# A change to a kernel

A Trainium2 kernel in raw Bass. Each change is traced through the code before it is run; then its result is given, and at the end why.

## The inputs

From the reference program:

~~~python
kernel_name = 'mk_gnn_preln_d2_gnn_r8_42a9e3'
~~~

The reference program's inputs, by name, type and shape:

~~~text
x: float32 [6250, 128]
src: int32 [106250]
dst: int32 [106250]
edge_attr_64: float32 [106250, 64]
edge_weight: float32 [106250]
L0_gnn_W: float32 [128, 128]
L0_gnn_b_lin: float32 [128]
L0_gnn_alpha: float32 [1, 4, 64]
L0_gnn_bias: float32 [128]
L1_gnn_We1: float32 [64, 128]
L1_gnn_be1: float32 [128]
L1_gnn_We2: float32 [128, 128]
L1_gnn_be2: float32 [128]
L1_gnn_Wt: float32 [1, 128]
L1_gnn_bt: float32 [128]
L1_gnn_Wn1: float32 [256, 128]
L1_gnn_bn1: float32 [128]
L1_gnn_Wn2: float32 [128, 128]
L1_gnn_bn2: float32 [128]
~~~

## The kernel

This version passes the check below. Parts that the changes do not touch are left out, as marked.

~~~python
from contextlib import ExitStack
import concourse.bass as bass
from concourse import mybir
from concourse.alu_op_type import AluOpType as ALU
P = 128
N = 6250
E = 106250
CH = 128
EC = 64
HEADS = 4
HC = CH // HEADS
SH = 2
# ... lines 13 to 19 left out
TG = 4
# ... lines 21 to 36 left out
SPAN_SIZES = [HALF] + [RG] * (ROUNDS - 1) + [HALF]
SPANS = [(sum(SPAN_SIZES[:r]), z) for r, z in enumerate(SPAN_SIZES)]
TURNS = len(SPANS)
# ... lines 40 to 45 left out
LINE_TILES = [g * TG for g in range(20, SPANS[TURNS - 1][0], 14)]
# ... lines 47 to 56 left out
ACT_TILES0 = [SPANS[r][0] * TG + 1 for r in range(ACT_TURNS + 2, TURNS, ACT_TURNS)]
# ... lines 58 to 65 left out
LAST, CLOSE = TURNS - 1, TURNS - 2
STAGES = [0, SPANS[LAST][0] - FIRST_END, PARTS]
assert STAGES == [0, 9, 13] and SPANS[CLOSE][1] == RG
# ... lines 69 to 74 left out
def gnn_layers(nc, a, out, table1, table2, table3):
# ... lines 76 to 80 left out
    with ctx:
# ... lines 82 to 88 left out
        bank = [pair[n // 2][:, n % 2, :] for n in range(4)] + [b[:, :] for b in upper]
        both_sums = [pair[n][:, :, :] for n in range(2)]
        row_sums = [bank[0], bank[2]]
# ... lines 92 to 98 left out
        ident = sb("ident", [P, P])
# ... lines 100 to 113 left out
        with ExitStack() as st:
# ... lines 115 to 150 left out
            sizes = sorted({z for _, z in SPANS})
# ... lines 152 to 195 left out
            def converted(r):
                last = (SPANS[r][0] + SPANS[r][1]) * TG
# ... lines 198 to 205 left out
            oh0, scaled0, agg0, acc0 = (sem(n) for n in ("oh0", "scaled0", "agg0", "acc0"))
# ... lines 207 to 246 left out
            def tiles(r):
                return SPANS[r][1] * TG
# ... lines 249 to 252 left out
            def groups(r):
                return range(SPANS[r][0], SPANS[r][0] + SPANS[r][1])
# ... lines 255 to 265 left out
            def ring_parts(r):
                n, end = SPANS[r][0] * TG, (SPANS[r][0] + SPANS[r][1]) * TG
# ... lines 268 to 326 left out
            def first_gpsimd(gp):
# ... lines 328 to 330 left out
                gp.memset(ident[:, :], 0.0).then_inc(sel_done, 1)
                gp.wait_ge(sel_done, 1)
                gp.affine_select(out=ident[:, :], in_=ident[:, :], compare_op=ALU.not_equal, fill=1.0, base=0,
# ... lines 334 to 394 left out
            def first_vector(dve):
# ... lines 396 to 475 left out
                def keep_row_penalties(r):
                    dve.wait_ge(pen_turned, r + 1)
                    note(dve.tensor_copy(data_cols(pens[SPANS[r][1]][:, :, :], r), turned_cols(0, r)))
# ... lines 479 to 485 left out
                def scan_row_ends(r):
                    z, step = SPANS[r][1], pitch(r)
# ... lines 488 to 496 left out
                    if r + 1 < TURNS:
                        note(dve.tensor_copy(edge_of[SPANS[r + 1][1]][:, 0, 0::pitch(r + 1)], runs[z][:, 0, tiles(r)::step]))
# ... lines 499 to 517 left out
                def add(n, v):
                    if n:
                        dve.wait_ge(acc0, n)
                    dve.tensor_tensor(acc2[:, :, ds(v, P)], acc2[:, :, ds(v, P)], both_sums[n // TG % 2][:, :, n % TG * P:(n % TG + 1) * P],
                                      ALU.add).then_inc(acc0, 1)
# ... lines 523 to 590 left out
                for r in range(1, LAST):
# ... lines 592 to 606 left out
                    dve.wait_ge(acc0, (span[-1] + 1) * TG)
# ... lines 608 to 611 left out
                logits_at, ends_at, carries_at, _ = parts_after(LAST)
                for k, g in enumerate(groups(CLOSE)):
# ... lines 614 to 628 left out
                g1 = SPANS[LAST][0]
# ... lines 630 to 633 left out
                dve.wait_ge(acc0, g1 * TG)
# ... lines 635 to 671 left out
                scaled_sums(11)
                mix(11)
                scaled_sums(12)
                mix(12)
                dve.wait_ge(count_kept, 2)
            def first_tensor(pe):
                pe.wait_ge(w_in, 16)
                pe.wait_ge(sel_done, 3)
                pe.transpose(bank[7][:, 0:P], w0[:, :], ident[:, :]).then_inc(w_t, 1)
                pe.wait_ge(w_tc, 1)
                pe.wait_ge(alpha_in, 16 * HEADS)
                pe.matmul(bank[7][:, P:P + HEADS], w0_t[:, :], alpha_bd[:, :], start=True, stop=True)
                pe.wait_ge(blin_done, 1)
                pe.matmul(bank[7][:, P + 8:P + 8 + HEADS], blin_rep[:, :], alpha_bd[:, :], start=True, stop=True).then_inc(wa_done, 1)
                def turn(w):
                    pe.wait_ge(normed_in, ahead(w + 1))
                    if w >= 2:
                        pe.wait_ge(copied, w - 1)
                    for j in range(size(w)):
                        last = pe.transpose(row_sums[w % 2][:, j * P:(j + 1) * P], normed[:, w % 2, j, :], ident[:, :])
                    last.then_inc(turned, 1)
                def project(w):
                    if w == 0:
                        pe.wait_ge(wa_copied, 2)
                    pe.wait_ge(copied, w + 1)
                    if w >= 3:
                        pe.wait_ge(rows_done, w - 2)
                    for j in range(size(w)):
                        last = pe.matmul(product(w)[:, j, :], feats_t[:, w % 2, j * P:(j + 1) * P], w0_ext[:, 0:width(w)], start=True, stop=True)
                    last.then_inc(projected, 1)
                for s in range(WORK + 1):
                    if s < WORK:
                        turn(s)
                    if s >= 1:
                        project(s - 1)
                def turn_own(w):
                    if w == 0:
                        pe.wait_ge(logits_in, UNITS_A)
                        pe.wait_ge(copied, WORK)
                    if w >= 2:
                        pe.wait_ge(own_in, w - 1)
                    for j in range(size(w)):
                        last = pe.transpose(row_sums[w % 2][:, j * P:(j + 1) * P], feat[:, starts(w) + j, 0:CH], ident[:, :])
                    last.then_inc(own_t, 1)
                for w in range(UNITS_A):
                    turn_own(w)
                pe.wait_ge(set_done, 5 + 2 * SH + 3 * len(sizes))
                def turn_penalties(r):
                    n, step = lines(r), SH * pitch(r)
                    pe.wait_ge(pen_ready, r + 1)
                    for way in range(2):
                        last = pe.transpose(bank[5][0:1, way * step:way * step + n], row_pen[0:n, way:way + 1], ident[0:n, 0:n])
                    last.then_inc(pen_turned, 1)
                def turn_logits(r):
                    n = lines(r)
                    pe.wait_ge(lg_kept, sum(len(ring_parts(q)) for q in range(r + 1)))
                    pe.transpose(bank[4][0:n, 0:P], lg_cols[SPANS[r][1]][:, 0:n], ident[:, :]).then_inc(lg_turned, 1)
                def turn_row_ends(r):
                    n, step = lines(r), SH * pitch(r)
                    pe.wait_ge(seg_ready, r + 1)
                    for way, col in enumerate((P - 1, 0)):
                        last = pe.transpose(bank[5][0:1, (2 + way) * step:(2 + way) * step + n], seg_max[0:n, col:col + 1], ident[0:n, 0:n])
                    last.then_inc(ends_turned, 1)
                def turn_carries(r):
                    n = lines(r)
                    pe.wait_ge(rows_ready, 2 * (r + 1))
                    for way in range(2):
                        last = pe.matmul(bank[5][0:n, CARRY + way:CARRY + way + 1], runs[SPANS[r][1]][:, way, 2 * way:2 * way + n], ident[0:1, 0:1], start=True, stop=True)
                    last.then_inc(carry_turned, 1)
                def spread_delta(r):
                    pe.wait_ge(delta_ready, r + 1)
                    pe.wait_ge(shift_ready, r + 1)
                    for h in range(SH):
                        pe.matmul(bank[4][:, P:P + 1], select[:, h, :], delta[:, 1, h:h + 1], start=(h == 0), stop=(h == SH - 1))
                    for h in range(SH):
                        last = pe.matmul(bank[4][:, P + 1:P + 2], select_w[:, h, :], delta[:, 1, h:h + 1], start=(h == 0), stop=(h == SH - 1))
                    last.then_inc(spread, 1)
                def turn_weights(r):
                    n, step = lines(r), SH * pitch(r)
                    pe.wait_ge(w_ready, r + 1)
# ... lines 752 to 757 stand in the diff
                        pe.wait_ge(ew_ready, 2 * (r + 1))
                    pe.wait_ge(oh0, (g + 1) * TG)
                    if g >= 2:
                        pe.wait_ge(acc0, (g - 1) * TG)
                    for t in range(TG):
                        pe.matmul(stat_sums[g % 2][t * Q4:t * Q4 + LCOL, t * P:(t + 1) * P], edge_w[:, r % 2, k * TG + t, :], onehot[:, g % 2, t, :],
# ... lines 764 to 769 stand in the diff
                    last.then_inc(agg0, 1)
                def before_turn(name):
                    held = [m for m in turns_taken[:turns_taken.index(name)] if turn_bank[m] == turn_bank[name]]
                    if held:
                        kind, u = held[-1][0], int(held[-1][1:])
                        if kind == "t":
                            pe.wait_ge(sums_kept, u + 1)
                        else:
                            pe.wait_ge(parted, u + 1)
                def turn_stats(u):
                    before_turn(f"t{u}")
                    pe.wait_ge(acc0, (FIRST_END + u + 1) * TG)
                    for j, b in enumerate(range(CUTS[u], CUTS[u + 1])):
                        last = pe.transpose(stat_bank(u)[:, j * P:(j + 1) * P], acc_w[:, b * P:(b + 1) * P], ident[:, :])
                    last.then_inc(sw_t, 1)
                def turn_sums(u):
                    before_turn(f"s{u}")
                    for j, b in enumerate(range(CUTS[u], CUTS[u + 1])):
                        last = pe.transpose(sum_bank(u)[:, j * P:(j + 1) * P], acc[:, b * P:(b + 1) * P], ident[:, :])
                    last.then_inc(s_t, 1)
                turn_penalties(0)
                turn_logits(0)
                turn_row_ends(0)
                turn_carries(0)
                turn_weights(0)
                for r in range(1, LAST):
                    for k, g in enumerate(groups(r - 1)):
# ... lines 797 to 806 stand in the diff
                    if k == 1:
                        turn_penalties(LAST)
                    if k == logits_at:
                        turn_logits(LAST)
                    if k == ends_at:
                        turn_row_ends(LAST)
                    if k == carries_at:
                        turn_carries(LAST)
                    if k == weights_at:
                        turn_weights(LAST)
                    if k >= 1:
                        turn_stats(k - 1)
                turn_stats(7)
                turn_stats(8)
                g1 = SPANS[LAST][0]
                sum_group(LAST, g1)
                turn_sums(0)
                turn_sums(1)
                sum_group(LAST, g1 + 1)
                turn_sums(2)
                sum_group(LAST, g1 + 2)
                turn_sums(3)
                turn_stats(9)
                sum_group(LAST, g1 + 3)
                turn_sums(4)
                for u in range(10, 13):
                    turn_stats(u)
                for u in range(5, 13):
                    turn_sums(u)
            def first_scalar(act):
                act.dma_start(w0[:, :], a["W"]).then_inc(w_in, 16)
                act.wait_ge(const_set, 1)
                for h in range(HEADS):
                    half = (h % 2) * 64
                    act.dma_start(alpha_bd[half:half + 64, h:h + 1], a["alpha"][0, h, :].rearrange("(c o) -> c o", o=1)).then_inc(alpha_in, 16)
                act.dma_start(blin_col[:, :], a["b_lin"].rearrange("(c o) -> c o", o=1)).then_inc(blin_in, 16)
                act.dma_start(bias_ext[:, 0:CH], a["b_lin"].partition_broadcast(P)).then_inc(blin_in, 16)
                def root(w):
                    if w == 0:
                        act.wait_ge(sel_done, 3)
                    act.wait_ge(mean_done, ahead(w + 1))
                    act.activation(std0[:, kept(w)], mean_var0[:, kept(w), 1:2].rearrange("p b o -> p (b o)"), ACT.Sqrt,
                                   bias=eps_col[:, 0:1]).then_inc(std0_done, 1)
                def normalize(w):
                    act.wait_ge(norm_done, w + 1)
                    if w >= 2:
                        act.wait_ge(turned, w - 1)
                    for j in range(size(w)):
                        at = w * UA + j
                        act.activation(normed[:, w % 2, j, :], taken(w)[:, j, :], ACT.Relu, scale=rstd0[:, at:at + 1],
                                       bias=shift0[:, at:at + 1]).then_inc(normed_in, 1)
                def keep(w):
                    act.wait_ge(turned, w + 1)
                    if w >= 2:
                        act.wait_ge(projected, w - 1)
                    m = size(w) * P
                    act.copy(feats_t[:, w % 2, 0:m], row_sums[w % 2][:, 0:m]).then_inc(copied, 1)
                root(0)
                root(1)
                normalize(0)
                act.wait_ge(w_t, 1)
                act.copy(w0_t[:, :], bank[7][:, 0:P]).then_inc(w_tc, 1)
                act.wait_ge(blin_in, 16 * 2)
                act.activation(blin_rep[:, :], ident[:, :], ACT.Identity, bias=blin_col[:, 0:1], scale=0.0).then_inc(blin_done, 1)
                act.copy(w0_ext[:, 0:CH], w0[:, :]).then_inc(wa_copied, 1)
                act.wait_ge(wa_done, 1)
                act.copy(w0_ext[:, CH:], bank[7][:, P:P + HEADS]).then_inc(wa_copied, 1)
                act.copy(bias_ext[:, CH:], bank[7][:, P + 8:P + 8 + HEADS]).then_inc(ba_ready, 1)
                for s in range(1, WORK + 1):
                    if s + 1 < WORK:
                        root(s + 1)
                    if s < WORK:
                        normalize(s)
                    keep(s - 1)
                def keep_own(w):
                    act.wait_ge(own_t, w + 1)
                    m = size(w) * P
                    act.copy(acc[SH * HC:, starts(w) * P:starts(w) * P + m], row_sums[w % 2][SH * HC:, 0:m]).then_inc(own_in, 1)
                for w in range(UNITS_A):
                    keep_own(w)
                act.wait_ge(set_done, 5 + 2 * SH + 3 * len(sizes))
                def keep_logits(r):
                    if r < RAW_TURNS:
                        act.wait_ge(logits_in, converted(r))
                    if r == LAST:
                        act.wait_ge(tail_in, 16 * (E % P))
                    for g in groups(r)[::HALF]:
                        act.wait_ge(half_in[g % RING // HALF], gathered_until(g))
                    for n, end in ring_parts(r):
                        o = n - SPANS[r][0] * TG
                        into = lg_cols[SPANS[r][1]][:, :].rearrange("p (h n) -> p h n", h=SH)[:, :, o:o + end - n]
                        if n in LINE_TILES:
                            j = LINE_TILES.index(n)
                            act.wait_ge(line_in[j % LINE_SLOTS], line_total(j))
                            act.copy(into, rows_x[:, j % LINE_SLOTS:j % LINE_SLOTS + 1, CH:RW].rearrange("p t h -> p h t")).then_inc(lg_kept, 1)
                        elif n in ACT_TILES0:
                            j = ACT_TILES0.index(n)
                            act.wait_ge(act_row_in[j % 2], 16 * P * (j // 2 + 1))
                            act.copy(into, rows_w[:, j % 2:j % 2 + 1, CH:RW].rearrange("p t h -> p h t")).then_inc(lg_kept, 1)
                        else:
                            s = n % (RING * TG)
                            act.copy(into, rows0[:, s:s + end - n, CH:RW].rearrange("p t h -> p h t")).then_inc(lg_kept, 1)
                def shares_up(i):
                    act.wait_ge(e_in, 2 * (i + 1))
# ... lines 911 to 929 left out
                def scale_group(r, g):
                    for t in range(TG):
                        for h in range(SH):
                            row = row_of(g * TG + t)[:, h * HC:(h + 1) * HC]
                            act.activation(row, row, ACT.Copy, scale=edge_w[:, r % 2, (g - SPANS[r][0]) * TG + t, h:h + 1]).then_inc(scaled0, 1)
# ... lines 935 to 950 left out
                for r in range(TURNS):
# ... lines 952 to 954 left out
                    for k, g in enumerate(groups(r)):
# ... lines 956 to 964 left out
                        if r == CLOSE and k == parts_after(LAST)[0]:
                            keep_logits(r + 1)
                    fetch(r)
                    if r < CLOSE:
                        keep_logits(r + 1)
                shares_up(1)
        with ExitStack() as st:
# ... lines 972 to 1130 left out
            def second_tensor(pe):
                def turn(u):
# ... lines 1133 to 1135 left out
                    for j in range(members(u)):
                        last = pe.transpose(bank[2 + u % 2][:, j * P:(j + 1) * P], normed_of(u)[:, j, :], ident[:, :])
# ... lines 1138 to 1364 left out
        with nc.Block() as block:
            @block.gpsimd
            def _(gp):
# ... lines 1368 to 1370 left out
            def _(act):
# ... lines 1372 to 1374 left out
            def _(sp):
# ... lines 1376 to 1378 left out
            def _(pe):
# ... lines 1380 to 1382 left out
            def _(dve):
                first_vector(dve)
                second_vector(dve)
def kernel(**inputs):
# ... lines 1387 to 1400 left out
    halo = np.concatenate([padded(halo[g * TG:(g + z) * TG], (z * TG + 2, P + 2)) for g, z in SPANS for _ in range(SH)])
# ... lines 1402 to 1430 left out
~~~

## The check

Each version is built for the chip and then run in the instruction-level simulator with its race detector on. The run must end, and the outputs must be finite and agree with the reference within bounds. A version can fail by a data race, a semaphore race, a deadlock, NaN or inf, wrong values, a read of memory that it has not written, or a refusal by the build. The simulator fills memory that was never written with NaN and refuses most reads of bytes that still belong to an earlier tile. The race detector takes semaphore waits and drains, with what follows from them, as order. Queue order serves between TensorE's matmuls and transposes, except in the row-tile case below; on another engine it does not order a compute instruction's write after an earlier compute instruction's read, whatever the distance. It also counts as data races, when nothing orders them, two engines on one PSUM bank and 32-partition quadrant, reads included; two matmuls from different row tiles of one tiling mode into one bank and quadrant; and two Pool instructions in which different Q7 cores both read or both write the same 16 partitions, the cores being counted from each operand's start partition. A wait on an engine's compute instruction covers its earlier compute instructions. Most reads of SBUF or PSUM bytes last written under another tensor's name are refused, padding included.

## Change 1, to the kernel above

~~~diff
--- before.py
+++ after.py
@@ -752,6 +752,9 @@
                     pe.transpose(bank[5][:, WCOL:WCOL + n], weights[0:n, 0, :], ident[0:n, 0:n])
                     pe.wait_ge(top_ready, r + 1)
                     pe.transpose(bank[5][:, WCOL + step:WCOL + step + n], weights[0:n, 1, :], ident[0:n, 0:n]).then_inc(w_turned, 1)
+                def keep_busy(g, n):
+                    for t in range(n):
+                        pe.matmul(row_sums[g % 2][:, t % TG * P:(t % TG + 1) * P], ident[:, :], ident[:, :], start=True, stop=True)
                 def sum_group(r, g):
                     k = g - SPANS[r][0]
                     if k == 0:
@@ -764,6 +767,8 @@
                                   start=True, stop=True)
                     if k == 0:
                         spread_delta(r)
+                    if r >= CLOSE:
+                        keep_busy(g, TG)
                     pe.wait_ge(scaled0, (g + 1) * TG * SH)
                     for t in range(TG):
                         last = pe.matmul(row_sums[g % 2][:, t * P:(t + 1) * P], row_of(g * TG + t)[:, 0:CH], onehot[:, g % 2, t, :], start=True, stop=True)
@@ -797,10 +802,20 @@
                         sum_group(r - 1, g)
                         if k == 1:
                             turn_penalties(r)
+                    ahead_of = SPANS[CLOSE][0] if r == CLOSE else None
                     turn_logits(r)
+                    if ahead_of:
+                        pe.wait_ge(acc0, (ahead_of - 1) * TG)
+                        keep_busy(ahead_of, 2)
                     turn_row_ends(r)
+                    if ahead_of:
+                        keep_busy(ahead_of, 4)
                     turn_carries(r)
+                    if ahead_of:
+                        keep_busy(ahead_of, 6)
                     turn_weights(r)
+                    if ahead_of:
+                        keep_busy(ahead_of, 4)
                 logits_at, ends_at, carries_at, weights_at = parts_after(LAST)
                 for k, g in enumerate(groups(CLOSE)):
                     sum_group(CLOSE, g)
~~~

### Trace

1. Hunks in order.
- Hunk 1 adds `keep_busy(g, n)`: n matmuls of `ident` by `ident` into `row_sums[g % 2]`, columns `t % TG * P` onward.
- Hunk 2 calls `keep_busy(g, TG)` in `sum_group` when `r >= CLOSE`, between `spread_delta` and the `scaled0` wait.
- Hunk 3 sets `ahead_of` to the first group of CLOSE, adds a PE wait on `acc0` after `turn_logits(r)`, and puts 2, 4, 6 and 4 filler matmuls around the later turn helpers.

2. Operands of hunk 1. `row_sums = [bank[0], bank[2]]`, and `ident` is `[P, P]`. The stationary and moving operands are both 128 by 128 of one dtype, and `ident` already serves as the matrix operand in transposes beside `w0` and as a matmul operand in `turn_carries`. With `TG = 4`, the column starts are 0, 128, 256 and 384, ending at 512, which is one whole 2 KiB bank in fp32. For n = 6, t = 4 and 5 wrap to columns 0 and 128. No output crosses a bank, and the destination is PSUM, the only one TensorE can write.

3. Is `ident` written before these reads? `first_gpsimd` clears it and applies `affine_select`. The PE begins with `pe.wait_ge(sel_done, 3)`, long before CLOSE, and its own transposes already read all of `ident` after that wait. No printed line rewrites it later in this phase. This closes at the `sel_done` wait.

4. Hunk 2, who else uses the bank? The reader is `add`: `both_sums[n // TG % 2][:, :, n % TG * P:...]`. This covers both banks of a pair, so it includes `row_sums[g % 2]`. `sum_group` has `if g >= 2: pe.wait_ge(acc0, (g - 1) * TG)` ahead of its stat matmuls. Let g0 be the first group of CLOSE.
- First trip, g = g0: the wait is (g0 - 1) * 4. Groups 0 to g0 - 2 hold exactly that many adds, so the earlier user of this parity has been read completely.
- A middle trip, g = g0 + 1: the wait is g0 * 4, which covers group g0 - 1, the same parity as g0 + 1.
- Last trip, g = g1 + 3: the wait is (g1 + 2) * 4, which covers group g1 + 1, the same parity.
Add n increments by one and first waits `acc0 >= n`, so the count names a definite prefix of adds. The filler stands behind this wait on the same queue.

5. Can the DVE be adding group g - 1 during the filler? Yes, but that group lives in the other pair. For g even, the filler writes bank 0 and group g - 1 is read from banks 2 and 3. Collisions go by bank and quadrant, so different banks are clean.

6. Can group g's add read identity data in place of sums? The filler comes before the real row matmuls, which write all four column blocks with `start=True, stop=True`. Only the last of those increments `agg0`. TensorE matmuls start and complete in program order, as the Trainium skill's TensorE page states, so the real results replace the filler data. The filler increments nothing, so `agg0` keeps its count.

7. Can clearing the written-bits hurt an open accumulation? The Trainium skill's PSUM page says a first matmul clears the bits of the whole bank on the quadrants written. The open-group pattern nearby is `spread_delta`: `start=(h == 0), stop=(h == SH - 1)` into bank 4. It is finished before the filler, and bank 4 is neither bank 0 nor 2. The row sums each take one matmul with no accumulation across instructions. The stat results lie in `stat_sums`, whose definition is left out. They are finished single matmuls, and the original row matmuls of the same group clear bank 0 or 2 after them in any case, so the filler clears nothing that the original did not.

8. Hunk 2 in the LAST turn: do `turn_stats` and `turn_sums` results sit in bank 0 or 2 while a filler lands? `stat_bank`, `sum_bank` and `turn_bank` are left out. What the printed lines show is that `sum_group(LAST, ...)` writes the entire `row_sums[g % 2]` shortly afterwards, behind only `scaled0`, which counts ACT scaling and not the reading of turned sums. A turn result in that bank would need protection already for those matmuls. The calls of `turn_sums(5)` to `turn_sums(12)` come after the last filler. Nothing printed places a turn result under the earlier fillers.

9. Hunk 3, the index. CLOSE = TURNS - 2 lies in `range(1, LAST)` as its last trip. `SPANS[CLOSE][0]` is a positive group number, hence truthy. For every other r it is None and nothing changes. At that point the PE has issued `sum_group(CLOSE - 1, g0 - 1)`, the last of its span.

10. Hunk 3, the race. The wait is `acc0 >= (g0 - 1) * TG`, which completes groups up to g0 - 2. `keep_busy(g0, ...)` writes `row_sums[g0 % 2]`, the parity of g0 - 2. The adds of g0 - 1, possibly still running, read the other pair. All 16 fillers fall behind this one wait, and no real result is put in that bank until `sum_group(CLOSE, g0)`. The interleaved helpers write bank 5, whose readers are untouched by bank 0 or 2. Their own increments `ends_turned`, `carry_turned` and `w_turned` stay attached to the same instructions.

11. Hunk 3, the deadlock question: does the DVE need `turn_row_ends(CLOSE)` before it adds group g0 - 2? The PE now holds back `ends_turned` until those adds finish. Their inputs exist, since `agg0` for g0 - 2 and g0 - 1 belongs to matmuls already issued. On the DVE, the loop `for r in range(1, LAST)` holds `dve.wait_ge(acc0, (span[-1] + 1) * TG)`. If `span` is the groups of r - 1, as the PE loop has it, this is g0 * TG for r = CLOSE, above the PE's threshold. Since only DVE adds raise `acc0`, the adds up to g0 - 1 must precede it in the queue. Lines 592 to 606, which could hold an `ends_turned` wait ahead of the adds, and the four lines after it are left out. The printed wait near the end of the body fits adds first and row scan afterwards. `turn_logits(CLOSE)` is still issued before the new wait, so a DVE step needing `lg_turned` is not held. No printed line forms a cycle.

12. ACT neighbours. `scale_group` for CLOSE needs shares derived from the turned weights, later than the new wait. The adds of g0 - 2 need only the scaling of group g0 - 2, which its `sum_group` already waited for. No cycle runs through ACT. In hunk 2 the filler adds no wait, so it cannot block anything.

13. Weighing. The riskiest new access is the filler before `turn_row_ends(CLOSE)`, writing a bank that the DVE reads through `both_sums`; `pe.wait_ge(acc0, (ahead_of - 1) * TG)` closes it. The remaining risks are the unseen DVE order around that wait, which would mean a hang, and the unseen turn bank map, which would mean a race. The filler data is overwritten before any `agg0` increment. The forecast is a pass.

Verdict before the run: it passes the check (chance of passing: 90 in 100).

### Result

The version passed the check. It also gave the right result on a Trainium2 chip.

## Why change 1 passed

A near version failed with a data race:

~~~text
PsumBankConflict: PSUM bank conflict (core 0): DVE READ(bank4) and the earlier PE WRITE(bank4) both use PSUM bank 4, partitions 0-31, and nothing orders them: the earlier instruction is PE instruction #2154 and engine DVE is only synchronized with PE instructions through #2148.
Prior Instruction I-48875 :  PE Matmult out=[dt.float32@bank4_set+256:[[512, 128], [1, 128]]] in=[dt.float32@ident_set:[[128, 128], [1, 128]], dt.float32@ident_set:[[128, 128], [1, 128]]] start_tensor_calc=True stop_tensor_calc=True tile_size=(128, 128) tile_position=(0, 0) 
[cut]
~~~

From that version to this one (the hunks that bear on the fault; one other is left out):

~~~diff
--- before.py
+++ after.py
@@ -753,4 +753,7 @@
                     pe.wait_ge(top_ready, r + 1)
                     pe.transpose(bank[5][:, WCOL + step:WCOL + step + n], weights[0:n, 1, :], ident[0:n, 0:n]).then_inc(w_turned, 1)
+                def keep_busy(g, n):
+                    for t in range(n):
+                        pe.matmul(row_sums[g % 2][:, t % TG * P:(t % TG + 1) * P], ident[:, :], ident[:, :], start=True, stop=True)
                 def sum_group(r, g):
                     k = g - SPANS[r][0]
@@ -788,7 +793,4 @@
                         last = pe.transpose(sum_bank(u)[:, j * P:(j + 1) * P], acc[:, b * P:(b + 1) * P], ident[:, :])
                     last.then_inc(s_t, 1)
-                def keep_busy(n):
-                    for _ in range(n):
-                        pe.matmul(bank[4][:, 2 * P:3 * P], ident[:, :], ident[:, :], start=True, stop=True)
                 turn_penalties(0)
                 turn_logits(0)
@@ -801,18 +803,21 @@
                         if k == 1:
                             turn_penalties(r)
+                    ahead_of = SPANS[CLOSE][0] if r == CLOSE else None
                     turn_logits(r)
+                    if ahead_of:
+                        pe.wait_ge(acc0, (ahead_of - 1) * TG)
+                        keep_busy(ahead_of, 2)
                     turn_row_ends(r)
-                    if r == CLOSE:
-                        keep_busy(2)
+                    if ahead_of:
+                        keep_busy(ahead_of, 4)
                     turn_carries(r)
-                    if r == CLOSE:
-                        keep_busy(6)
+                    if ahead_of:
+                        keep_busy(ahead_of, 6)
                     turn_weights(r)
-                    if r == CLOSE:
-                        keep_busy(4)
+                    if ahead_of:
+                        keep_busy(ahead_of, 4)
                 logits_at, ends_at, carries_at, weights_at = parts_after(LAST)
                 for k, g in enumerate(groups(CLOSE)):
                     sum_group(CLOSE, g)
-                    keep_busy(3)
                     if k == 1:
                         turn_penalties(LAST)
@@ -830,14 +835,10 @@
                 turn_stats(8)
                 g1 = SPANS[LAST][0]
-                keep_busy(4)
                 sum_group(LAST, g1)
-                keep_busy(4)
                 turn_sums(0)
                 turn_sums(1)
                 sum_group(LAST, g1 + 1)
-                keep_busy(4)
                 turn_sums(2)
                 sum_group(LAST, g1 + 2)
-                keep_busy(4)
                 turn_sums(3)
                 turn_stats(9)
~~~

The easiest place to break was the filler before `turn_row_ends(r)`, which writes `row_sums` outside `sum_group`. The DVE reads those banks through `both_sums`. With g0 = `SPANS[CLOSE][0]`, `pe.wait_ge(acc0, (ahead_of - 1) * TG)` waits for the adds of groups 0 to g0 - 2, so the parity of g0 is free. Adds of g0 - 1 may still run, but they read the other bank pair. Inside `sum_group`, `pe.wait_ge(acc0, (g - 1) * TG)` does the same. The real row matmuls then overwrite the filler before `agg0` rises, since matmuls complete in program order.

The near version wrote `bank[4][:, 2 * P:3 * P]` with no wait of its own. Its message names a PE matmul of `ident` by `ident` at `bank4_set+256`, unordered with a DVE read of bank 4, the DVE being synchronized only through #2148 against #2154. Columns 256 onward miss the turned logits (0 to 127) and the `spread_delta` columns (128 and 129), so disjoint columns gave no protection. The message names neither the DVE line nor the `keep_busy` call; the read is likely of the turned logits. The deciding rule, in the message and on the PSUM skill page, is that two engines on one bank and quadrant must be ordered, reads included.

The trace in hindsight. The forecast was right. Steps 4, 5 and 10 decided it: the `acc0` thresholds (g0 - 1) * 4, g0 * 4 and (g1 + 2) * 4 recount correctly against the parity of each group, and the adds in flight use the other pair. Step 8 rests on the left-out `stat_bank`, `sum_bank` and `turn_bank`, and its argument from `scaled0` is only an inference, because order can also follow through ACT's own waits. Step 11 rests on left-out DVE lines and a guess at `span`; step 12 guesses at how the shares are made. The clean run settles both doubts for the check: no hang from the new wait, and no conflict with the turned sums.

To carry over. When filler matmuls are added to keep TensorE busy, check that the whole target bank is free of other engines' unordered reads and writes, here by a wait that counts the last reader of that bank, and that a real result in the filler's columns overwrites the filler before its semaphore rises. Unused columns of a bank still being read are not enough.
